# Destination windows padded to whole groups of four tiles, so that the collect phase accumulates each group in PSUM and adds it once

A Trainium2 kernel in raw Bass, reviewed for correctness before it was run.

## The reference

~~~python
import numpy as np
import jax
import jax.numpy as jnp
def _softmax(x, axis=-1):
    return jax.nn.softmax(x, axis=axis)
def _gelu(x):
    return jax.nn.gelu(x, approximate=True)
def _silu(x):
    return jax.nn.silu(x)
def _sigmoid(x):
    return jax.nn.sigmoid(x)
def _layernorm(x, axis=-1, eps=1e-05):
    m = jnp.mean(x, axis=axis, keepdims=True)
    v = jnp.var(x, axis=axis, keepdims=True)
    return (x - m) / jnp.sqrt(v + eps)
def _scatter_add(tgt, idx, src, axis=0):
    return tgt.at[idx].add(src)
def _segment_sum(src, seg, n):
    return jax.ops.segment_sum(src, seg, n)
kernel_name = 'mk_gnn_resnorm_d2_gnn_r8_6a9ec3'
def setup_inputs(seed: int=0):
    np.random.seed(seed)
    _w = jnp.asarray
    def _rec_inputs():
        import jax
        import jax.numpy as jnp
        _gk = jax.random.key(seed)
        x = -0.000202 + 1 * jax.random.normal(jax.random.fold_in(_gk, 1), (6250, 128), jnp.float32)
        src = jax.random.randint(jax.random.fold_in(_gk, 2), (100000,), 0, 6250, jnp.int32)
        dst = jnp.minimum((6250 * jax.random.uniform(jax.random.fold_in(_gk, 3), (100000,)) ** 2.0).astype(jnp.int32), 49999)
        _o = jnp.argsort(dst, stable=True)
        src = src[_o]
        dst = dst[_o]
        edge_attr_2 = 0.000279007 + 1.00013 * jax.random.normal(jax.random.fold_in(_gk, 11), (100000, 2), jnp.float32)
        edge_attr_8 = 0.000398945 + 1.00003 * jax.random.normal(jax.random.fold_in(_gk, 12), (100000, 8), jnp.float32)
        return (x, src, dst, edge_attr_2, edge_attr_8)
    x, src, dst, edge_attr_2, edge_attr_8 = _rec_inputs()
    def _L0_gnn_setup():
        import jax, jax.numpy as jnp
        import numpy as np
        N = 6250
        E = 100000
        F = 128
        H = 8
        D = F // H
        key = jax.random.key(seed)
        ks = jax.random.split(key, 12)
        s = 0.02
        return {'node_features': jax.random.normal(ks[0], (N, F), dtype=jnp.float32), 'edge_index': jax.random.randint(ks[1], (2, E), 0, N, dtype=jnp.int32), 'attention_mask': jax.random.normal(ks[2], (E, H), dtype=jnp.float32), 'Wq': jax.random.normal(ks[3], (F, F), dtype=jnp.float32) * s, 'bq': jnp.zeros((F,), dtype=jnp.float32), 'Wk': jax.random.normal(ks[4], (F, F), dtype=jnp.float32) * s, 'bk': jnp.zeros((F,), dtype=jnp.float32), 'Wv': jax.random.normal(ks[5], (F, F), dtype=jnp.float32) * s, 'bv': jnp.zeros((F,), dtype=jnp.float32), 'Wo': jax.random.normal(ks[6], (F, F), dtype=jnp.float32) * s, 'bo': jnp.zeros((F,), dtype=jnp.float32)}
    _L0_gnn_all = _L0_gnn_setup()
    _L0_gnn_in = {k: v for k, v in _L0_gnn_all.items() if k in ('Wq', 'bq', 'Wk', 'bk', 'Wv', 'bv', 'Wo', 'bo')}
    del _L0_gnn_all
    def _L1_gnn_setup():
        import jax, jax.numpy as jnp
        import numpy as np
        N_NODES = 6250
        N_EDGES = 75000
        IN_NF = 128
        OUT_NF = 128
        HID = 128
        IN_EF = 2
        def _linear_params(key, fan_in, fan_out):
            kw, kb = jax.random.split(key)
            bound = 1.0 / np.sqrt(fan_in)
            W = jax.random.uniform(kw, (fan_in, fan_out), minval=-bound, maxval=bound, dtype=jnp.float32)
            b = jax.random.uniform(kb, (fan_out,), minval=-bound, maxval=bound, dtype=jnp.float32)
            return (W, b)
        key = jax.random.key(seed)
        ks = jax.random.split(key, 8)
        x = jax.random.normal(ks[0], (N_NODES, IN_NF), dtype=jnp.float32)
        edge_features = jax.random.normal(ks[1], (N_EDGES, IN_EF), dtype=jnp.float32)
        edge_idx = jax.random.randint(ks[2], (2, N_EDGES), 0, N_NODES, dtype=jnp.int64 if jax.config.jax_enable_x64 else jnp.int32)
        eW1, eb1 = _linear_params(ks[3], IN_NF * 2 + IN_EF, HID)
        eW2, eb2 = _linear_params(ks[4], HID, HID)
        nW1, nb1 = _linear_params(ks[5], HID + IN_NF, HID)
        nW2, nb2 = _linear_params(ks[6], HID, OUT_NF)
        return {'x': x, 'edge_features': edge_features, 'edge_idx': edge_idx, 'eW1': eW1, 'eb1': eb1, 'eW2': eW2, 'eb2': eb2, 'nW1': nW1, 'nb1': nb1, 'nW2': nW2, 'nb2': nb2}
    _L1_gnn_all = _L1_gnn_setup()
    _L1_gnn_in = {k: v for k, v in _L1_gnn_all.items() if k in ('eW1', 'eb1', 'eW2', 'eb2', 'nW1', 'nb1', 'nW2', 'nb2')}
    del _L1_gnn_all
    return {'x': x, 'src': src, 'dst': dst, 'edge_attr_2': edge_attr_2, 'edge_attr_8': edge_attr_8, 'L0_gnn_Wq': _L0_gnn_in['Wq'], 'L0_gnn_bq': _L0_gnn_in['bq'], 'L0_gnn_Wk': _L0_gnn_in['Wk'], 'L0_gnn_bk': _L0_gnn_in['bk'], 'L0_gnn_Wv': _L0_gnn_in['Wv'], 'L0_gnn_bv': _L0_gnn_in['bv'], 'L0_gnn_Wo': _L0_gnn_in['Wo'], 'L0_gnn_bo': _L0_gnn_in['bo'], 'L1_gnn_eW1': _L1_gnn_in['eW1'], 'L1_gnn_eb1': _L1_gnn_in['eb1'], 'L1_gnn_eW2': _L1_gnn_in['eW2'], 'L1_gnn_eb2': _L1_gnn_in['eb2'], 'L1_gnn_nW1': _L1_gnn_in['nW1'], 'L1_gnn_nb1': _L1_gnn_in['nb1'], 'L1_gnn_nW2': _L1_gnn_in['nW2'], 'L1_gnn_nb2': _L1_gnn_in['nb2']}
def reference(x, src, dst, edge_attr_2, edge_attr_8, L0_gnn_Wq, L0_gnn_bq, L0_gnn_Wk, L0_gnn_bk, L0_gnn_Wv, L0_gnn_bv, L0_gnn_Wo, L0_gnn_bo, L1_gnn_eW1, L1_gnn_eb1, L1_gnn_eW2, L1_gnn_eb2, L1_gnn_nW1, L1_gnn_nb1, L1_gnn_nW2, L1_gnn_nb2):
    import jax
    import jax.numpy as jnp
    def _L0_gnn_ref(node_features, edge_index, attention_mask, Wq, bq, Wk, bk, Wv, bv, Wo, bo):
        import jax, jax.numpy as jnp
        import numpy as np
        N = 6250
        E = 100000
        F = 128
        H = 8
        D = F // H
        src, dest = (edge_index[0], edge_index[1])
        q = (node_features @ Wq.T + bq).reshape(N, H, D)
        k = (node_features @ Wk.T + bk).reshape(N, H, D)
        v = (node_features @ Wv.T + bv).reshape(N, H, D)
        scores = jnp.sum(q[src] * k[dest], axis=-1) / jnp.sqrt(jnp.float32(D))
        scores = scores + attention_mask
        seg_max = jax.ops.segment_max(scores, src, num_segments=N)
        ex = jnp.exp(scores - seg_max[src])
        seg_sum = jax.ops.segment_sum(ex, src, num_segments=N)
        weights = ex / seg_sum[src]
        weighted = v[src] * weights[:, :, None]
        out = jax.ops.segment_sum(weighted, dest, num_segments=N)
        out = out.reshape(N, F)
        return out @ Wo.T + bo
    def _L1_gnn_ref(x, edge_features, edge_idx, eW1, eb1, eW2, eb2, nW1, nb1, nW2, nb2):
        import jax, jax.numpy as jnp
        import numpy as np
        N_NODES = 6250
        N_EDGES = 75000
        IN_NF = 128
        OUT_NF = 128
        HID = 128
        IN_EF = 2
        def _linear_params(key, fan_in, fan_out):
            kw, kb = jax.random.split(key)
            bound = 1.0 / np.sqrt(fan_in)
            W = jax.random.uniform(kw, (fan_in, fan_out), minval=-bound, maxval=bound, dtype=jnp.float32)
            b = jax.random.uniform(kb, (fan_out,), minval=-bound, maxval=bound, dtype=jnp.float32)
            return (W, b)
        row, col = (edge_idx[0], edge_idx[1])
        edge_in = jnp.concatenate([x[row], x[col], edge_features], axis=-1)
        h = jax.nn.silu(edge_in @ eW1 + eb1)
        edge_feat = jax.nn.silu(h @ eW2 + eb2)
        agg = jax.ops.segment_sum(edge_feat, row, num_segments=x.shape[0])
        node_in = jnp.concatenate([x, agg], axis=-1)
        out = jax.nn.silu(node_in @ nW1 + nb1) @ nW2 + nb2
        return out
    edge_index = jnp.stack([src, dst])
    x = _layernorm(x + _L0_gnn_ref(x, edge_index, edge_attr_8, L0_gnn_Wq, L0_gnn_bq, L0_gnn_Wk, L0_gnn_bk, L0_gnn_Wv, L0_gnn_bv, L0_gnn_Wo, L0_gnn_bo), axis=-1)
    x = _layernorm(x + _L1_gnn_ref(x, edge_attr_2, edge_index, L1_gnn_eW1, L1_gnn_eb1, L1_gnn_eW2, L1_gnn_eb2, L1_gnn_nW1, L1_gnn_nb1, L1_gnn_nW2, L1_gnn_nb2), axis=-1)
    return x
_drawn_inputs = setup_inputs
def setup_inputs(seed=0):
    import zlib
    import numpy as np
    out = dict(_drawn_inputs(seed))
    spreads = {'L0_gnn_bq': (0.0, 0.8),
     'L0_gnn_bk': (0.0, 0.8),
     'L0_gnn_bv': (0.0, 0.1),
     'L0_gnn_bo': (0.0, 0.1)}
    factors = {'edge_attr_2': 8.0,
     'edge_attr_8': 3.83,
     'L0_gnn_Wq': 8.0,
     'L0_gnn_Wk': 8.0,
     'L0_gnn_Wv': 3.018,
     'L1_gnn_eb1': 4.234,
     'L1_gnn_nb1': 4.889}
    for name, (base, spread) in spreads.items():
        noise = np.random.default_rng([zlib.crc32(name.encode()), seed]).standard_normal(out[name].shape)
        drawn = base * np.exp(spread * noise) if base else spread * noise
        out[name] = jnp.asarray(drawn.astype(out[name].dtype))
    for name, factor in factors.items():
        out[name] = (out[name] * factor).astype(out[name].dtype)
    return out
~~~

## The kernel before

This version passed the check below.

Parts that the change does not touch are left out, as marked.

~~~python
from contextlib import ExitStack
import concourse.bass as bass
from concourse import mybir
ALU = mybir.AluOpType
ACT = mybir.ActivationFunctionType
AX_X = mybir.AxisListType.X
F32 = mybir.dt.float32
BF16 = mybir.dt.bfloat16
I32 = mybir.dt.int32
P = 128
N = 6250
E = 100000
F = 128
H = 8
D = F // H
NW = -(-N // P)
NP = NW * P
LAST = N - (NW - 1) * P
EL = 125
ET = E // EL
G = 4
NT = -(-(E // P + NW) // (2 * G)) * 2 * G
SLOTS = NT * P
PAIRS = NT // (2 * G)
R = 16
C_ATTR, C_DST, C_SL, C_DL, C_ROW = 8, 10, 11, 12, 13
CW = 132
NOROW = float(1 << 20)
BIG = float(2 ** 100)
EPS = 1e-5
PG = 8
PB = ET // PG
EC = 10
RF = NT // 16
CF = 8
class Ctx:
    pass
def semaphores(nc, stack, names):
    return [stack.enter_context(nc.semaphore(n)) for n in names.split()]
# ... lines 40 to 50 left out
def constants(c):
    nc, k = c.nc, c.stack
    sb = lambda n, s, d: k.enter_context(nc.sbuf_tensor(n, s, d))
    c.iota = sb("iota", [P, P], F32)
    c.ident = sb("ident", [P, P], F32)
    c.identb = sb("identb", [P, P], BF16)
    c.bigid = sb("bigid", [P, P], BF16)
    c.tri = sb("tri", [P, P], BF16)
    c.ones = sb("ones", [P, P], BF16)
    c.mtab = sb("mtab", [P, NW * H], F32)
    c.dtab = sb("dtab", [P, NW * H], F32)
    c.win = {s: sb("win_" + s, [1, NT], I32) for s in ("src", "dst")}
    (s_set,) = semaphores(nc, c.sems, "const_set")
    with ExitStack() as t:
        ii = t.enter_context(nc.sbuf_tensor("iota_int", [P, P], I32))
        with nc.Block() as block:
            @block.gpsimd
            def _(pool):
                pool.iota(ii[:, :], pattern=[[1, P]], base=0, channel_multiplier=0).then_inc(s_set, 1)
                pool.memset(c.ident[:, :], 0.0).then_inc(s_set, 1)
                pool.memset(c.identb[:, :], 0.0).then_inc(s_set, 1)
                pool.memset(c.bigid[:, :], 0.0).then_inc(s_set, 1)
                pool.memset(c.tri[:, :], 1.0).then_inc(s_set, 1)
                pool.memset(c.ones[:, :], 1.0).then_inc(s_set, 1)
                pool.wait_ge(s_set, 6)
                pool.tensor_copy(c.iota[:, :], ii[:, :])
# ... lines 77 to 81 left out
def split_table(c, name):
    nc = c.nc
    s_part, s_rest = semaphores(nc, c.sems, f"{name}_part {name}_rest")
    with nc.Block() as block:
        @block.vector
        def _(dve):
            for j in range(3):
                dve.tensor_copy(c.tab[:, j, :], c.work[:, :]).then_inc(s_part, 1)
                if j < 2:
                    dve.wait_ge(s_part, j + 1)
                    dve.tensor_tensor(c.work[:, :], c.work[:, :], c.tab[:, j, :], ALU.subtract).then_inc(s_rest, 1)
                    dve.wait_ge(s_rest, j + 1)
SIDES = ("src", "dst")
def load_edges(c, a, e):
    nc = c.nc
    s_def, s_ids, s_in, s_win, s_lane = semaphores(nc, c.sems, "defaults_set ids_in edges_in window_of lane_of")
    c.s_rfill, c.s_cfill = semaphores(nc, c.stack, "records_filled contributions_filled")
    s_zero, s_rcopy = semaphores(nc, c.sems, "fill_zeroed record_parts")
    with nc.Block() as block:
# ... lines 101 to 114 left out
        def _(sp):
            sp.wait_ge(s_def, 8)
            for s in SIDES:
                sp.dma_start(e.ids[s][0:EL, :], a[s].rearrange("(p t) -> p t", p=EL)).then_inc(s_ids, 16)
            sp.dma_start(e.attr[0:EL, :], a["edge_attr_2"].rearrange("(p t) c -> p (t c)", p=EL)).then_inc(s_in, 16)
            sp.dma_start(e.mask[0:EL, :], a["edge_attr_8"].rearrange("(p t) c -> p (t c)", p=EL)).then_inc(s_in, 16)
            for j in range(NT // RF):
                sp.dma_start(c.rec_dram[:, j * RF * R:(j + 1) * RF * R],
                             c.rfill[:, :, :].rearrange("p t r -> p (t r)")).then_inc(c.s_rfill, 16)
            for j in range(NT // CF):
                sp.dma_start(c.row_dram[:, j * CF * CW:(j + 1) * CF * CW],
                             c.fill[:, :, :].rearrange("p t r -> p (t r)")).then_inc(c.s_cfill, 16)
        @block.vector
        def _(dve):
            dve.wait_ge(s_ids, 32)
            for n, s in enumerate(SIDES):
                dve.tensor_scalar(e.tmpi[:, n, :], e.ids[s][:, :], 7, None, ALU.arith_shift_right).then_inc(s_win, 1)
                dve.wait_ge(s_win, 2 * n + 1)
                dve.tensor_copy(e.hi[s][:, :], e.tmpi[:, n, :]).then_inc(s_win, 1)
                dve.wait_ge(s_win, 2 * n + 2)
                dve.tensor_scalar(e.tmpi[:, n, :], e.ids[s][:, :], P - 1, None, ALU.bitwise_and).then_inc(s_lane, 1)
                dve.wait_ge(s_lane, 2 * n + 1)
                col = C_SL if s == "src" else C_DL
                dve.tensor_copy(e.rec[:, :, col], e.tmpi[:, n, :]).then_inc(s_lane, 1)
            dve.tensor_copy(e.rec[:, :, C_DST], e.ids["dst"][:, :]).then_inc(s_rcopy, 1)
        @block.scalar
        def _(act):
            act.wait_ge(s_in, 32)
            act.activation(e.rec[:, :, 0:H], e.mask[:, :].rearrange("p (t h) -> p t h", h=H), ACT.Copy).then_inc(s_rcopy, 1)
            act.activation(e.rec[:, :, C_ATTR:C_ATTR + 2], e.attr[:, :].rearrange("p (t h) -> p t h", h=2),
# ... lines 145 to 148 left out
def count_windows(c, e):
    nc = c.nc
    s_oh0, s_oh1, s_mm0, s_mm1, s_sum, s_step, s_turn, s_past, s_row = semaphores(
        nc, c.sems, "count_onehot0 count_onehot1 counted0 counted1 window_sums base_step ends_turned tile_past tile_windows")
    s_oh, s_mm = (s_oh0, s_oh1), (s_mm0, s_mm1)
    (s_z, s_io) = semaphores(nc, c.sems, "zero_set tile_iota")
    with ExitStack() as t:
        sb = lambda n, s, d: t.enter_context(nc.sbuf_tensor(n, s, d))
# ... lines 157 to 164 left out
        one = sb("one_f", [P, NW], F32)
        past = sb("past", [P, 2, NT], BF16)
        tio = sb("tile_io", [P, NT], F32)
        tii = sb("tile_ii", [P, NT], I32)
        ps_c = [t.enter_context(nc.psum_tensor(f"ps_count{n}", [P, 512], F32)) for n in range(2)]
        ps_e = t.enter_context(nc.psum_tensor("ps_ends", [P, 512], F32))
        ps_w = [t.enter_context(nc.psum_tensor(f"ps_win{n}", [P, 512], F32)) for n in range(4)]
        IT = ET // EC
        HT = NT // 2
        with nc.Block() as block:
            @block.gpsimd
            def _(pool):
                pool.memset(zero[:, :], 0.0).then_inc(s_z, 1)
                pool.memset(one[:, :], 1.0).then_inc(s_z, 1)
                pool.memset(endc[:, :], 1e9).then_inc(s_z, 1)
                pool.iota(tii[:, :], pattern=[[1, NT]], base=0, channel_multiplier=0).then_inc(s_io, 1)
                pool.wait_ge(s_io, 1)
                pool.tensor_copy(tio[:, :], tii[:, :]).then_inc(s_io, 1)
            @block.vector
            def _(dve):
                def one_hot(i, n, first):
                    if not first:
                        dve.wait_ge(s_mm[n], i)
                    windows_onehot(dve, c, e, SIDES[n], i * EC, EC, oh[:, n]).then_inc(s_oh[n], 1)
                for n in range(2):
                    one_hot(0, n, True)
# ... lines 191 to 193 left out
                for n in range(2):
                    dve.wait_ge(s_mm[n], IT + 1)
                    dve.tensor_reduce(cnt[:, n, :], ps_c[n][:, 0:EC * NW].rearrange("p (j w) -> p w j", w=NW),
                                      AX_X, ALU.add).then_inc(s_sum, 1)
                dve.wait_ge(s_sum, 2)
                dve.wait_ge(s_z, 3)
                steps = [0]
                def step(ins):
                    steps[0] += 1
                    ins.then_inc(s_step, 1)
                    dve.wait_ge(s_step, steps[0])
                step(dve.tensor_scalar(cnti[:, :, :], cnt[:, :, :], float(P - 1), None, ALU.add))
                step(dve.tensor_scalar(cnti2[:, :, :], cnti[:, :, :], 7, None, ALU.arith_shift_right))
                step(dve.tensor_copy(til[:, :, :], cnti2[:, :, :]))
                for n in range(2):
                    step(dve.tensor_tensor_scan(ends[:, n, :], one[:, :], til[:, n, :], 0.0, ALU.mult, ALU.add))
                step(dve.tensor_tensor(til[:, :, :], ends[:, :, :], til[:, :, :], ALU.subtract))
                for n in range(2):
                    step(dve.tensor_scalar(e.run[SIDES[n]][:, 0, :], til[:, n, :], float(P), None, ALU.mult))
                dve.wait_ge(s_turn, 2)
                for n in range(2):
                    step(dve.tensor_copy(endc[0:NW, n:n + 1], ps_e[0:NW, n * P:n * P + 1]))
                dve.wait_ge(s_io, 2)
                for n in range(2):
                    dve.tensor_scalar(past[:, n, :], tio[:, :], endc[:, n:n + 1], None, ALU.is_ge).then_inc(s_past, 1)
                for n in range(2):
                    for h in range(2):
                        dve.wait_ge(s_row, 2 * n + h + 1)
                        dve.tensor_scalar(c.win[SIDES[n]][0:1, h * HT:(h + 1) * HT], ps_w[2 * n + h][0:1, 0:HT],
                                          float(NW - 1), None, ALU.min)
            @block.tensor
            def _(pe):
                pe.wait_ge(s_z, 3)
                for n in range(2):
                    pe.matmul(ps_c[n][:, 0:EC * NW], c.ones[:, :], zero[:, 0:EC * NW], start=True, stop=False)
                with pe.Fori(0, IT) as i:
                    for n in range(2):
                        pe.wait_ge(s_oh[n], i + 1)
                        pe.matmul(ps_c[n][:, 0:EC * NW], c.ones[:, :], oh[:, n].rearrange("p j w -> p (j w)"),
                                  start=False, stop=False, skip_group_check=True).then_inc(s_mm[n], 1)
                for n in range(2):
                    pe.matmul(ps_c[n][:, 0:EC * NW], c.ones[:, :], zero[:, 0:EC * NW], start=False,
                              stop=True).then_inc(s_mm[n], 1)
                pe.wait_ge(s_step, 5)
                for n in range(2):
                    pe.transpose(ps_e[0:NW, n * P:(n + 1) * P], ends[:, n, :], c.ident[:, :]).then_inc(s_turn, 1)
                for n in range(2):
                    pe.wait_ge(s_past, n + 1)
                    for h in range(2):
                        pe.matmul(ps_w[2 * n + h][:, 0:HT], c.ones[:, :], past[:, n, h * HT:(h + 1) * HT],
                                  start=True, stop=True).then_inc(s_row, 1)
def place_and_project(c, e, a):
    nc = c.nc
    names = ("place_onehot before after_start masked slot running slot_int slot_lane slot_tile lane_part "
             "row_of rec_slot row_index")
    (s_oh, s_cum, s_add, s_msk, s_slot, s_run, s_int, s_lane, s_tile, s_lp, s_row, s_rec, s_idx) = semaphores(
        nc, c.sems, names)
    s_sent = semaphores(nc, c.stack, "records_sent0 records_sent1")
    (s_turn, s_init) = semaphores(nc, c.sems, "scatter_turn place_init")
    s_x = semaphores(nc, c.sems, "x_in0 x_in1")
    s_kout = semaphores(nc, c.sems, "k_out0 k_out1")
    s_w, s_one, s_mm, s_q, s_k, s_v, s_vturn, s_qp, s_qr, s_tab = semaphores(
        nc, c.sems, "w_in one_set qkv_ready q_read k_read v_read v_turn q_part q_rest q_table")
    IT = ET // PG
    LOT = 4
    with ExitStack() as t:
        sb = lambda n, s, d: t.enter_context(nc.sbuf_tensor(n, s, d))
# ... lines 261 to 279 left out
        ps = {s: [t.enter_context(nc.psum_tensor(f"ps_before_{s}{b}", [P, 512], F32)) for b in range(2)]
              for s in SIDES}
        psx = [t.enter_context(nc.psum_tensor(f"ps_qkv{b}", [P, 512], F32)) for b in range(2)]
        with nc.Block() as block:
            @block.sync
            def _(sp):
                for j, (m, v) in enumerate((("WqT", "bq"), ("WkT", "bk"), ("WvT", "bv"))):
                    sp.dma_start(w[:, j * F:(j + 1) * F], a[m]).then_inc(s_w, 16)
                    sp.dma_start(bias[:, j * F:(j + 1) * F], a[v].rearrange("(o n) -> o n", o=1)).then_inc(s_w, 16)
                def load(win, n, cols=P):
                    wait_count(sp, s_mm, win - 1)
                    sp.dma_start(xt[:, n, 0:cols], a["xT"][:, bass.ds(win * P, cols)]).then_inc(s_x[n], 16)
                def store(win, n):
# ... lines 293 to 300 left out
                store(NW - 3, 0)
                load(NW - 1, 0, LAST)
                store(NW - 2, 1)
                store(NW - 1, 0)
                sp.wait_ge(s_kout[0], 16 * (NW // 2 + 1))
                sp.wait_ge(s_kout[1], 16 * (NW // 2))
                sp.wait_ge(c.s_cfill, 16 * (NT // CF))
            @block.vector
            def _(dve):
                dve.wait_ge(s_init, 4)
                def one_hots(g, half):
                    wait_count(dve, s_cum, 2 * (g - 1))
                    wait_count(dve, s_msk, 2 * (g - 1))
                    for s in SIDES:
                        windows_onehot(dve, c, e, s, g * PG, PG, oh[s][:, half, 0:PG]).then_inc(s_oh, 1)
                def query_part(win, j):
                    src = qt[:, win_half[0], :] if j == 0 else qr[:, j - 1, :]
# ... lines 318 to 320 left out
                    else:
                        dve.wait_ge(s_qr, 2 * win + j)
                    dve.tensor_copy(qp[:, j, :], src).then_inc(s_qp, 1)
                def query_rest(win, j):
                    src = qt[:, win_half[0], :] if j == 0 else qr[:, j - 1, :]
                    dve.wait_ge(s_qp, 3 * win + j + 1)
                    dve.tensor_tensor(qr[:, j, :], src, qp[:, j, :], ALU.subtract).then_inc(s_qr, 1)
                def query_table(win):
                    dve.wait_ge(s_qp, 3 * win + 3)
# ... lines 330 to 332 left out
                def place(g, half, win=None, ahead=True):
# ... lines 334 to 337 left out
                    for n, s in enumerate(SIDES):
# ... lines 339 to 341 left out
                        dve.tensor_tensor(cum[s][:, :, :], before[:, 0:PG * NW].rearrange("p (j w) -> p j w", w=NW),
                                          start.to_broadcast([P, PG, NW]), ALU.add).then_inc(s_add, 1)
                        dve.tensor_tensor(e.run[s][:, 1 - half, :], before[:, PG * NW:(PG + 1) * NW],
                                          e.run[s][:, half, :], ALU.add).then_inc(s_run, 1)
                        if win is not None:
                            query_rest(win, n)
                        dve.wait_ge(s_add, 2 * g + n + 1)
                        dve.tensor_tensor(cum[s][:, :, :], cum[s][:, :, :], oh[s][:, half, 0:PG],
                                          ALU.mult).then_inc(s_msk, 1)
                        if win is not None:
                            query_part(win, n + 1)
                        dve.wait_ge(s_msk, 2 * g + n + 1)
                        dve.tensor_reduce(slot[:, n, :], cum[s][:, :, :], AX_X, ALU.add).then_inc(s_slot, 1)
                    if win is not None:
                        query_table(win)
                    dve.wait_ge(s_slot, 2 * g + 2)
                    dve.wait_ge(s_run, 2 * g + 2)
                    dve.tensor_copy(sloti[:, :, :], slot[:, :, :]).then_inc(s_int, 1)
                    dve.wait_ge(s_int, g + 1)
                    dve.tensor_scalar(lane[:, :, :], sloti[:, :, :], P - 1, None, ALU.bitwise_and).then_inc(s_lane, 1)
                    dve.tensor_scalar(tile[:, :, :], sloti[:, :, :], 7, None, ALU.arith_shift_right).then_inc(s_tile, 1)
                    dve.wait_ge(s_lane, g + 1)
                    dve.tensor_scalar(lanef[:, :, :], lane[:, :, :], float(NT), norow[:, 0:1], ALU.mult,
                                      ALU.add).then_inc(s_lp, 1)
                    dve.wait_ge(s_lp, g + 1)
                    dve.wait_ge(s_tile, g + 1)
                    wait_count(dve, s_sent[half], 8 * PG * (g - half))
                    dve.tensor_tensor(idx[:, half, :], lanef[:, 0, :], tile[:, 0, :], ALU.add).then_inc(s_idx, 1)
                    dve.tensor_copy(out[:, half, :, :], e.rec[:, bass.ds(g * PG, PG), :]).then_inc(s_rec, 1)
                    dve.wait_ge(s_rec, g + 1)
                    dve.tensor_tensor(out[:, half, :, C_ROW], lanef[:, 1, :], tile[:, 1, :], ALU.add).then_inc(s_row, 1)
                    dve.wait_ge(s_row, g + 1)
                def lot(i, last=False):
                    for n in range(LOT):
                        win_half[0] = n // 2
# ... lines 377 to 384 left out
            def _(act):
                def window(win, n):
                    act.wait_ge(s_mm, win + 1)
                    wait_count(act, s_qp, 3 * (win - 1))
                    act.activation(qt[:, n, :], psx[n][:, 0:F], ACT.Copy, scale=0.25).then_inc(s_q, 1)
                    wait_count(act, s_kout[n], 8 * (win - n))
                    act.activation(kt[:, n, :], psx[n][:, F:2 * F], ACT.Copy).then_inc(s_k, 1)
                    act.activation(c.vals[:, bass.ds(win * F, F)], psx[n][:, 2 * F:3 * F], ACT.Copy).then_inc(s_v, 1)
                for n in range(2):
                    window(n, n)
# ... lines 395 to 399 left out
            def _(pe):
# ... lines 401 to 403 left out
                def project(win, n):
                    pe.wait_ge(s_x[n], 8 * (win - n) + 16)
                    wait_count(pe, s_v, win - 1)
                    pe.matmul(psx[n][:, 0:3 * F], one[:, :], bias[:, :], start=True, stop=False)
                    pe.matmul(psx[n][:, 0:3 * F], xt[:, n, :], w[:, :], start=False, stop=True).then_inc(s_mm, 1)
                def before(g, half):
                    for n, s in enumerate(SIDES):
                        pe.wait_ge(s_oh, 2 * g + n + 1)
                        wait_count(pe, s_run, 2 * (g - 1))
                        to = ps[s][half]
# ... lines 414 to 420 left out
                        ins.then_inc(s_cum, 1)
                def lot(i, last=False):
                    for n in range(LOT):
                        before(LOT * i + n, n % 2)
# ... lines 425 to 431 left out
            def _(pool):
                for s in SIDES:
                    pool.memset(oh[s][:, :, PG:PG + 1, :], 0.0).then_inc(s_init, 1)
                pool.iota(lanes[:, :], pattern=[[0, 1]], base=0, channel_multiplier=1).then_inc(s_init, 1)
                pool.memset(one[:, :], 1.0).then_inc(s_one, 1)
                pool.wait_ge(s_init, 3)
                pool.tensor_scalar(norow[:, :], lanes[:, :], float(EL), NOROW, ALU.is_ge, ALU.mult).then_inc(s_init, 1)
                pool.wait_ge(c.s_rfill, 16 * (NT // RF))
                def send(g, half):
                    pool.wait_ge(s_row, g + 1)
                    pool.wait_ge(s_idx, g + 1)
                    pool.sem_inc(s_turn, 1)
                    for j in range(PG):
                        pool.indirect_dma_start(
                            c.rec_rows, bass.IndirectOffsetOnAxis(ap=idx[:, half, j:j + 1], axis=0),
                            out[:, half, j, :], None, bounds_check=SLOTS - 1, oob_is_err=False).then_inc(s_sent[half], 16)
                with pool.Fori(0, IT // 2) as i:
                    for half in range(2):
# ... lines 450 to 452 left out
NG = NT // G
RING = 4
# ... lines 455 to 484 left out
def score(c):
# ... lines 486 to 492 left out
    GH = G * H
    with ExitStack() as t:
        sb = lambda n, s, d: t.enter_context(nc.sbuf_tensor(n, s, d))
# ... lines 496 to 507 left out
        psq = [t.enter_context(nc.psum_tensor(f"ps_q{b}", [P, 512], F32)) for b in range(2)]
        pst = t.enter_context(nc.psum_tensor("ps_oht", [P, 1024], BF16))
        psp = t.enter_context(nc.psum_tensor("ps_pt", [P, 1024], BF16))
        psm = [t.enter_context(nc.psum_tensor(f"ps_spread{b}", [P, 1024], F32)) for b in range(2)]
# ... lines 512 to 671 left out
def split_maximum(c, mt):
    nc = c.nc
    s_part, s_rest = semaphores(nc, c.sems, "max_part max_rest")
    with ExitStack() as t:
        rest = t.enter_context(nc.sbuf_tensor("max_rests", [P, NW, H], F32))
# ... lines 677 to 686 left out
LG = 4
LT = LG * G
LOTS = NT // LT
SW = 32
def exps(c):
# ... lines 692 to 696 left out
    with ExitStack() as t:
        sb = lambda n, s, d: t.enter_context(nc.sbuf_tensor(n, s, d))
# ... lines 699 to 708 left out
        pst = [t.enter_context(nc.psum_tensor(f"ps_ex_oht{b}", [P, 1024], BF16)) for b in range(2)]
        psm = [t.enter_context(nc.psum_tensor(f"ps_ex_m{b}", [P, 512], F32)) for b in range(2)]
        psd = t.enter_context(nc.psum_tensor("ps_sums", [P, 2048], F32))
        with nc.Block() as block:
# ... lines 713 to 784 left out
            def _(pe):
# ... lines 786 to 788 left out
                def turn(g, r, q):
                    if q == 0:
                        pe.wait_ge(s_oh, g + 1)
                    wait_count(pe, s_oht, LG * g + q - 1)
                    for k in range(G):
                        ins = pe.transpose(pst[q % 2][:, k * P:(k + 1) * P], oh[:, r, q * G + k, :], c.identb[:, :])
                    ins.then_inc(s_tr, 1)
                def maxima(g, r, q, win):
# ... lines 797 to 804 left out
                    ins.then_inc(s_m, 1)
                def sums(g, r, q, win):
                    if q == 0:
                        pe.wait_ge(s_part, 3 * (g + 1))
# ... lines 809 to 846 left out
def weigh(c):
    nc = c.nc
    names = "we_onehot we_turned we_onehot_t we_v we_index we_contrib we_lane"
    (s_oh, s_tr, s_oht, s_v, s_idx, s_con, s_lane) = semaphores(nc, c.sems, names)
    s_sent = semaphores(nc, c.stack, "we_sent0 we_sent1")
    s_turn, s_pad = semaphores(nc, c.sems, "we_scatter_turn we_padded")
    with ExitStack() as t:
        sb = lambda n, s, d: t.enter_context(nc.sbuf_tensor(n, s, d))
# ... lines 855 to 858 left out
        pst = t.enter_context(nc.psum_tensor("ps_we_oht", [P, 1024], BF16))
        psv = [t.enter_context(nc.psum_tensor(f"ps_v{b}", [P, 512], F32)) for b in range(2)]
        with nc.Block() as block:
            @block.gpsimd
            def _(pool):
                def scatter(g, b):
                    pool.wait_ge(s_con, g + 1)
                    pool.wait_ge(s_lane, g + 1)
                    pool.wait_ge(s_idx, g + 1)
                    pool.sem_inc(s_turn, 1)
                    for k in range(G):
                        pool.indirect_dma_start(c.row_rows, bass.IndirectOffsetOnAxis(ap=idx[:, b, k:k + 1], axis=0),
                                                con[:, b, k, :], None, bounds_check=SLOTS - 1, oob_is_err=False
                                                ).then_inc(s_sent[b], 16)
                pool.wait_ge(s_pad, 1)
                with pool.Fori(0, PAIRS) as i:
                    for b in range(2):
                        scatter(2 * i + b, b)
                for b in range(2):
                    pool.wait_ge(s_sent[b], 16 * G * PAIRS)
            @block.vector
            def _(dve):
                dve.memset(con[:, :, :, F + 1:CW], 0.0).then_inc(s_pad, 1)
                def front(g, b):
                    wait_count(dve, s_tr, g - 1)
                    lane_onehot(dve, c, c.rec[:, bass.ds(g * G, G), C_SL], oh[:, b]).then_inc(s_oh, 1)
                def middle(g, b):
                    wait_count(dve, s_sent[b], 8 * G * (g - b))
                    rec = c.rec[:, bass.ds(g * G, G), :]
                    dve.tensor_copy(idx[:, b, :], rec[:, :, C_ROW]).then_inc(s_idx, 1)
                    dve.tensor_copy(con[:, b, :, F], rec[:, :, C_DL]).then_inc(s_lane, 1)
                    dve.wait_ge(s_v, g + 1)
                    ex = c.sc[:, bass.ds(g * G * H, G * H)].rearrange("p (k h) -> p k h", h=H)
                    dve.tensor_tensor(con[:, b, :, 0:F].rearrange("p k (h d) -> p k h d", d=D),
                                      psv[b][:, :].rearrange("p (k h d) -> p k h d", h=H, d=D),
                                      ex.unsqueeze(3).to_broadcast([P, G, H, D]), ALU.mult).then_inc(s_con, 1)
                def pair(i, last):
                    for b in range(2):
# ... lines 897 to 917 left out
            def _(pe):
                def values(g, b):
                    win = load_windows(pe, c, c.pe_regs, "src", g)
                    pe.wait_ge(s_oh, g + 1)
                    wait_count(pe, s_oht, g)
                    for k in range(G):
# ... lines 924 to 933 left out
                    values(b, b)
                with pe.Fori(1, PAIRS) as i:
                    for b in range(2):
                        values(2 * i + b, b)
def collect(c):
    nc = c.nc
    s_oh, s_mm, s_add, s_z = semaphores(nc, c.sems, "co_onehot co_sums co_added co_zeroed")
    s_in = semaphores(nc, c.sems, "co_in0 co_in1 co_in2 co_in3")
    with ExitStack() as t:
        sb = lambda n, s, d: t.enter_context(nc.sbuf_tensor(n, s, d))
        cin = sb("co_rows", [P, RING, G, CW], F32)
        oh = sb("co_oh", [P, 2, G, P], F32)
        ps = [t.enter_context(nc.psum_tensor(f"ps_co{b}", [P, 512], F32)) for b in range(2)]
        with nc.Block() as block:
            @block.sync
            def _(sp):
                def load(g, r):
                    wait_count(sp, s_mm, g - RING + 1)
                    sp.dma_start(cin[:, r].rearrange("p k c -> p (k c)"),
                                 c.row_dram[:, bass.ds(g * G * CW, G * CW)]).then_inc(s_in[r], 16)
                each_group(sp, load)
            @block.vector
            def _(dve):
                dve.memset(c.vals[:, :], 0.0).then_inc(s_add, 1)
                def one_hot(g, r, k):
                    if k == 0:
                        dve.wait_ge(s_in[r], ring_count(g, r, 16))
                        wait_count(dve, s_mm, g - 1)
                    dve.tensor_scalar(oh[:, r % 2, k, :], c.iota[:, :], cin[:, r, k, F:F + 1], None,
                                      ALU.is_equal).then_inc(s_oh, 1)
                def add(g, r, k, win):
                    if k == 0:
                        dve.wait_ge(s_mm, g + 1)
                    dve.wait_ge(s_add, G * g + k + 1)
                    acc = c.vals[:, bass.ds(win[k] * P, P)]
                    dve.tensor_tensor(acc, acc, ps[r % 2][:, k * P:(k + 1) * P], ALU.add).then_inc(s_add, 1)
                def step(g, r):
                    ahead, ahead_r, any_ahead = group_at(g, r, 1)
                    before, before_r, any_before = group_at(g, r, -1)
                    win = load_windows(dve, c, c.dve_regs, "dst", before) if any_before else None
                    for k in range(G):
                        if any_before:
                            add(before, before_r, k, win)
                        if any_ahead:
                            one_hot(ahead, ahead_r, k)
                each_group(dve, step, lead=1, lag=1)
            @block.tensor
            def _(pe):
                def sums(g, r):
                    pe.wait_ge(s_oh, G * (g + 1))
                    wait_count(pe, s_add, G * (g - 1) + 1)
                    for k in range(G):
                        ins = pe.matmul(ps[r % 2][:, k * P:(k + 1) * P], cin[:, r, k, 0:F], oh[:, r % 2, k, :],
                                        start=True, stop=True)
                    ins.then_inc(s_mm, 1)
                each_group(pe, sums)
def each_window(eng, body):
    for b in range(2):
        body(b, b, 1)
    with eng.Fori(1, NW // 2) as i:
        for b in range(2):
            body(2 * i + b, b, i + 1)
# ... lines 996 to 998 left out
def nodes1(c, a):
# ... lines 1000 to 1007 left out
    with ExitStack() as t:
        sb = lambda n, s, d: t.enter_context(nc.sbuf_tensor(n, s, d))
# ... lines 1010 to 1024 left out
        pso = [t.enter_context(nc.psum_tensor(f"ps_o{b}", [P, 512], F32)) for b in range(2)]
        psx = [t.enter_context(nc.psum_tensor(f"ps_x{b}", [P, 512], F32)) for b in range(2)]
        psab = [t.enter_context(nc.psum_tensor(f"ps_ab{b}", [P, 512], F32)) for b in range(2)]
        with nc.Block() as block:
# ... lines 1029 to 1033 left out
            def _(sp):
# ... lines 1035 to 1038 left out
                sp.dma_start(b1[:, :], row_vector(a["eb1"], F)).then_inc(s_w, 16)
                def load(w, b, use):
                    wait_count(sp, s_res, w - 1)
                    rows = LAST if isinstance(w, int) and w == NW - 1 else P
# ... lines 1043 to 1063 left out
            def _(act):
                act.wait_ge(s_set, 2)
                def window(w, b, use):
                    wait_count(act, s_o, w - 1)
                    act.sem_inc(s_turn, 1)
                    act.activation(accs[:, b, :], c.vals[:, bass.ds(w * P, P)], ACT.Copy).then_inc(s_acc, 1)
                    act.wait_ge(s_mv, w + 1)
                    wait_count(act, s_rstd, w)
# ... lines 1072 to 1122 left out
def attribute_parts(c, a, parts, weights):
    nc = c.nc
    s_w, s_part, s_rest, s_wp, s_sel, s_z = semaphores(nc, c.sems, "ap_w ap_part ap_rest ap_wp ap_sel ap_zeroed")
    K = 9 * 2 * G
    with ExitStack() as t:
        sb = lambda n, s, d: t.enter_context(nc.sbuf_tensor(n, s, d))
# ... lines 1129 to 1176 left out
def edges(c, a):
# ... lines 1178 to 1184 left out
    K = 9 * 2 * G
    with ExitStack() as t:
        sb = lambda n, s, d: t.enter_context(nc.sbuf_tensor(n, s, d))
# ... lines 1188 to 1202 left out
        pst = t.enter_context(nc.psum_tensor("ps_ed_oht", [P, 1024], BF16))
        psa = t.enter_context(nc.psum_tensor("ps_ed_att", [P, 1024], BF16))
        psz = [t.enter_context(nc.psum_tensor(f"ps_z{b}", [P, 512], F32)) for b in range(2)]
        pso = [t.enter_context(nc.psum_tensor(f"ps_ed_o{b}", [P, 512], F32)) for b in range(2)]
        pss = [t.enter_context(nc.psum_tensor(f"ps_ed_s{b}", [P, 512], F32)) for b in range(2)]
# ... lines 1208 to 1336 left out
def nodes2(c, a, out):
# ... lines 1338 to 1342 left out
    with ExitStack() as t:
        sb = lambda n, s, d: t.enter_context(nc.sbuf_tensor(n, s, d))
# ... lines 1345 to 1358 left out
        psh = [t.enter_context(nc.psum_tensor(f"ps_h{b}", [P, 512], F32)) for b in range(2)]
        pso = [t.enter_context(nc.psum_tensor(f"ps_n2o{b}", [P, 512], F32)) for b in range(2)]
        with nc.Block() as block:
# ... lines 1362 to 1366 left out
            def _(sp):
# ... lines 1368 to 1371 left out
                sp.dma_start(b2[:, :], row_vector(a["nb2"], F)).then_inc(s_w, 16)
                def load(w, b):
                    wait_count(sp, s_res, w - 1)
                    sp.dma_start(xr[:, b, :], c.x1_dram[bass.ds(w * P, P), :]).then_inc(s_x[b], 16)
# ... lines 1376 to 1392 left out
            def _(pe):
                pe.wait_ge(s_w, 80)
                def window(w, b, use):
                    wait_count(pe, s_hid, w - 1)
                    cols = bass.ds(w * P, P)
                    pe.matmul(psh[b][:, 0:P], wx[:, :], c.x1t[:, cols], start=True, stop=False)
                    pe.matmul(psh[b][:, 0:P], wa[:, :], c.vals[:, cols], start=False, stop=True).then_inc(s_pre, 1)
                    pe.wait_ge(s_hid, w + 1)
                    wait_count(pe, s_res, w - 1)
                    pe.matmul(pso[b][:, 0:F], hid[:, b, :], w2[:, :], start=True, stop=True).then_inc(s_o, 1)
                each_window(pe, window)
            @block.scalar
# ... lines 1405 to 1416 left out
            def _(dve):
                dve.wait_ge(s_w, 80)
                def window(w, b, use):
                    dve.wait_ge(s_x[b], 16 * use)
                    dve.wait_ge(s_o, w + 1)
                    wait_count(dve, s_y, w)
                    dve.tensor_tensor(res[:, :], pso[b][:, 0:F], xr[:, b, :], ALU.add).then_inc(s_res, 1)
                    dve.wait_ge(s_res, w + 1)
                    dve.tensor_tensor(res[:, :], res[:, :], b2[:, :], ALU.add).then_inc(s_sum, 1)
                    dve.wait_ge(s_sum, w + 1)
                    normalise(dve, c, w, res, stats, mv, std, rstd, (s_st, s_mv, s_std, s_rstd, s_dturn))
                    wait_count(dve, s_out[b], 16 * (use - 1))
                    dve.tensor_scalar(y[:, b, :], res[:, :], mv[:, 0:1], rstd[:, 0:1], ALU.subtract,
                                      ALU.mult).then_inc(s_y, 1)
                each_window(dve, window)
def clear_semaphores(c, sems):
# ... lines 1433 to 1438 left out
def program(nc, a, out, upto="all", dbg=None):
    with ExitStack() as stack:
        c = Ctx()
        c.nc, c.stack = nc, stack
        dram = lambda n, s: nc.dram_tensor(n, s, F32, kind="Internal").ap()
        c.k_dram = dram("k_rows_dram", [NP, F])
        c.b_dram = dram("b_rows_dram", [NP, F])
        c.x1_dram = dram("x1_rows_dram", [NP, F])
        c.rec_dram = dram("records_dram", [P, NT * R])
        c.rec_rows = c.rec_dram.rearrange("p (t r) -> (p t) r", r=R)
        c.row_dram = dram("contributions_dram", [P, NT * CW])
        c.row_rows = c.row_dram.rearrange("p (t r) -> (p t) r", r=CW)
        c.pe_regs = [nc.tensor.alloc_register(f"pe_window{k}") for k in range(2 * G)]
        c.more_pe_regs = [nc.tensor.alloc_register(f"pe_window_b{k}") for k in range(2 * G)]
        c.dve_regs = [nc.vector.alloc_register(f"dve_window{k}") for k in range(2 * G)]
        sb = lambda st, n, s, d: st.enter_context(nc.sbuf_tensor(n, s, d))
        with Epoch() as c.sems:
# ... lines 1456 to 1497 left out
def kernel(**inputs):
# ... lines 1499 to 1507 left out
    for name, v in given.items():
        v = np.ascontiguousarray(v)
        arrays[f"in_{name}_dram"] = v
        a[name] = nc.dram_tensor(f"in_{name}_dram", v.shape, mybir.dt.from_np(v.dtype), kind="ExternalInput").ap()
    out = nc.dram_tensor("out_dram", (N, F), F32, kind="ExternalOutput").ap()
# ... lines 1513 to 1516 left out
~~~

## The change

Each destination window now starts on a multiple of `G * P` = 512 slots, so the four tiles of any collect group belong to one window. The collect phase can then chain its four matmuls into one PSUM accumulation and add the result to `c.vals` once per group, with a single window register. One `lane_onehot` instruction replaces four one-hot instructions. The contribution buffer gets its own tile count, `NTD`, and source-side layouts keep `NT`.

~~~diff
--- before.py
+++ after.py
@@ -20,8 +20,9 @@
 ET = E // EL
 G = 4
 NT = -(-(E // P + NW) // (2 * G)) * 2 * G
 SLOTS = NT * P
+NTD = -(-(E // (G * P) + NW) // 4) * 4 * G
 PAIRS = NT // (2 * G)
 R = 16
 C_ATTR, C_DST, C_SL, C_DL, C_ROW = 8, 10, 11, 12, 13
 CW = 132
@@ -58,9 +59,9 @@
     c.tri = sb("tri", [P, P], BF16)
     c.ones = sb("ones", [P, P], BF16)
     c.mtab = sb("mtab", [P, NW * H], F32)
     c.dtab = sb("dtab", [P, NW * H], F32)
-    c.win = {s: sb("win_" + s, [1, NT], I32) for s in ("src", "dst")}
+    c.win = {"src": sb("win_src", [1, NT], I32), "dst": sb("win_dst", [1, NTD // G], I32)}
     (s_set,) = semaphores(nc, c.sems, "const_set")
     with ExitStack() as t:
         ii = t.enter_context(nc.sbuf_tensor("iota_int", [P, P], I32))
         with nc.Block() as block:
@@ -120,9 +121,9 @@
             sp.dma_start(e.mask[0:EL, :], a["edge_attr_8"].rearrange("(p t) c -> p (t c)", p=EL)).then_inc(s_in, 16)
             for j in range(NT // RF):
                 sp.dma_start(c.rec_dram[:, j * RF * R:(j + 1) * RF * R],
                              c.rfill[:, :, :].rearrange("p t r -> p (t r)")).then_inc(c.s_rfill, 16)
-            for j in range(NT // CF):
+            for j in range(NTD // CF):
                 sp.dma_start(c.row_dram[:, j * CF * CW:(j + 1) * CF * CW],
                              c.fill[:, :, :].rearrange("p t r -> p (t r)")).then_inc(c.s_cfill, 16)
         @block.vector
         def _(dve):
@@ -167,11 +168,13 @@
         tio = sb("tile_io", [P, NT], F32)
         tii = sb("tile_ii", [P, NT], I32)
         ps_c = [t.enter_context(nc.psum_tensor(f"ps_count{n}", [P, 512], F32)) for n in range(2)]
         ps_e = t.enter_context(nc.psum_tensor("ps_ends", [P, 512], F32))
-        ps_w = [t.enter_context(nc.psum_tensor(f"ps_win{n}", [P, 512], F32)) for n in range(4)]
+        ps_w = [t.enter_context(nc.psum_tensor(f"ps_win{n}", [P, 512], F32)) for n in range(3)]
         IT = ET // EC
         HT = NT // 2
+        UNIT = (P, G * P)
+        PIECES = ((0, 0, HT), (0, HT, HT), (1, 0, NTD // G))
         with nc.Block() as block:
             @block.gpsimd
             def _(pool):
                 pool.memset(zero[:, :], 0.0).then_inc(s_z, 1)
@@ -201,27 +204,28 @@
                 def step(ins):
                     steps[0] += 1
                     ins.then_inc(s_step, 1)
                     dve.wait_ge(s_step, steps[0])
-                step(dve.tensor_scalar(cnti[:, :, :], cnt[:, :, :], float(P - 1), None, ALU.add))
-                step(dve.tensor_scalar(cnti2[:, :, :], cnti[:, :, :], 7, None, ALU.arith_shift_right))
+                for n in range(2):
+                    step(dve.tensor_scalar(cnti[:, n, :], cnt[:, n, :], float(UNIT[n] - 1), None, ALU.add))
+                    step(dve.tensor_scalar(cnti2[:, n, :], cnti[:, n, :], UNIT[n].bit_length() - 1, None,
+                                           ALU.arith_shift_right))
                 step(dve.tensor_copy(til[:, :, :], cnti2[:, :, :]))
                 for n in range(2):
                     step(dve.tensor_tensor_scan(ends[:, n, :], one[:, :], til[:, n, :], 0.0, ALU.mult, ALU.add))
                 step(dve.tensor_tensor(til[:, :, :], ends[:, :, :], til[:, :, :], ALU.subtract))
                 for n in range(2):
-                    step(dve.tensor_scalar(e.run[SIDES[n]][:, 0, :], til[:, n, :], float(P), None, ALU.mult))
+                    step(dve.tensor_scalar(e.run[SIDES[n]][:, 0, :], til[:, n, :], float(UNIT[n]), None, ALU.mult))
                 dve.wait_ge(s_turn, 2)
                 for n in range(2):
                     step(dve.tensor_copy(endc[0:NW, n:n + 1], ps_e[0:NW, n * P:n * P + 1]))
                 dve.wait_ge(s_io, 2)
                 for n in range(2):
                     dve.tensor_scalar(past[:, n, :], tio[:, :], endc[:, n:n + 1], None, ALU.is_ge).then_inc(s_past, 1)
-                for n in range(2):
-                    for h in range(2):
-                        dve.wait_ge(s_row, 2 * n + h + 1)
-                        dve.tensor_scalar(c.win[SIDES[n]][0:1, h * HT:(h + 1) * HT], ps_w[2 * n + h][0:1, 0:HT],
-                                          float(NW - 1), None, ALU.min)
+                for j, (n, at, size) in enumerate(PIECES):
+                    dve.wait_ge(s_row, j + 1)
+                    dve.tensor_scalar(c.win[SIDES[n]][0:1, at:at + size], ps_w[j][0:1, 0:size], float(NW - 1), None,
+                                      ALU.min)
             @block.tensor
             def _(pe):
                 pe.wait_ge(s_z, 3)
                 for n in range(2):
@@ -233,16 +237,15 @@
                                   start=False, stop=False, skip_group_check=True).then_inc(s_mm[n], 1)
                 for n in range(2):
                     pe.matmul(ps_c[n][:, 0:EC * NW], c.ones[:, :], zero[:, 0:EC * NW], start=False,
                               stop=True).then_inc(s_mm[n], 1)
-                pe.wait_ge(s_step, 5)
+                pe.wait_ge(s_step, 7)
                 for n in range(2):
                     pe.transpose(ps_e[0:NW, n * P:(n + 1) * P], ends[:, n, :], c.ident[:, :]).then_inc(s_turn, 1)
-                for n in range(2):
+                for j, (n, at, size) in enumerate(PIECES):
                     pe.wait_ge(s_past, n + 1)
-                    for h in range(2):
-                        pe.matmul(ps_w[2 * n + h][:, 0:HT], c.ones[:, :], past[:, n, h * HT:(h + 1) * HT],
-                                  start=True, stop=True).then_inc(s_row, 1)
+                    pe.matmul(ps_w[j][:, 0:size], c.ones[:, :], past[:, n, at:at + size],
+                              start=True, stop=True).then_inc(s_row, 1)
 def place_and_project(c, e, a):
     nc = c.nc
     names = ("place_onehot before after_start masked slot running slot_int slot_lane slot_tile lane_part "
              "row_of rec_slot row_index")
@@ -303,9 +306,9 @@
                 store(NW - 2, 1)
                 store(NW - 1, 0)
                 sp.wait_ge(s_kout[0], 16 * (NW // 2 + 1))
                 sp.wait_ge(s_kout[1], 16 * (NW // 2))
-                sp.wait_ge(c.s_cfill, 16 * (NT // CF))
+                sp.wait_ge(c.s_cfill, 16 * (NTD // CF))
             @block.vector
             def _(dve):
                 dve.wait_ge(s_init, 4)
                 def one_hots(g, half):
@@ -360,11 +363,12 @@
                     dve.wait_ge(s_int, g + 1)
                     dve.tensor_scalar(lane[:, :, :], sloti[:, :, :], P - 1, None, ALU.bitwise_and).then_inc(s_lane, 1)
                     dve.tensor_scalar(tile[:, :, :], sloti[:, :, :], 7, None, ALU.arith_shift_right).then_inc(s_tile, 1)
                     dve.wait_ge(s_lane, g + 1)
-                    dve.tensor_scalar(lanef[:, :, :], lane[:, :, :], float(NT), norow[:, 0:1], ALU.mult,
-                                      ALU.add).then_inc(s_lp, 1)
-                    dve.wait_ge(s_lp, g + 1)
+                    for n, tiles in enumerate((NT, NTD)):
+                        dve.tensor_scalar(lanef[:, n, :], lane[:, n, :], float(tiles), norow[:, 0:1], ALU.mult,
+                                          ALU.add).then_inc(s_lp, 1)
+                    dve.wait_ge(s_lp, 2 * g + 2)
                     dve.wait_ge(s_tile, g + 1)
                     wait_count(dve, s_sent[half], 8 * PG * (g - half))
                     dve.tensor_tensor(idx[:, half, :], lanef[:, 0, :], tile[:, 0, :], ALU.add).then_inc(s_idx, 1)
                     dve.tensor_copy(out[:, half, :, :], e.rec[:, bass.ds(g * PG, PG), :]).then_inc(s_rec, 1)
@@ -867,9 +871,9 @@
                     pool.wait_ge(s_idx, g + 1)
                     pool.sem_inc(s_turn, 1)
                     for k in range(G):
                         pool.indirect_dma_start(c.row_rows, bass.IndirectOffsetOnAxis(ap=idx[:, b, k:k + 1], axis=0),
-                                                con[:, b, k, :], None, bounds_check=SLOTS - 1, oob_is_err=False
+                                                con[:, b, k, :], None, bounds_check=NTD * P - 1, oob_is_err=False
                                                 ).then_inc(s_sent[b], 16)
                 pool.wait_ge(s_pad, 1)
                 with pool.Fori(0, PAIRS) as i:
                     for b in range(2):
@@ -936,8 +940,9 @@
                     for b in range(2):
                         values(2 * i + b, b)
 def collect(c):
     nc = c.nc
+    groups = NTD // G
     s_oh, s_mm, s_add, s_z = semaphores(nc, c.sems, "co_onehot co_sums co_added co_zeroed")
     s_in = semaphores(nc, c.sems, "co_in0 co_in1 co_in2 co_in3")
     with ExitStack() as t:
         sb = lambda n, s, d: t.enter_context(nc.sbuf_tensor(n, s, d))
@@ -950,44 +955,39 @@
                 def load(g, r):
                     wait_count(sp, s_mm, g - RING + 1)
                     sp.dma_start(cin[:, r].rearrange("p k c -> p (k c)"),
                                  c.row_dram[:, bass.ds(g * G * CW, G * CW)]).then_inc(s_in[r], 16)
-                each_group(sp, load)
+                each_group(sp, load, groups=groups)
             @block.vector
             def _(dve):
                 dve.memset(c.vals[:, :], 0.0).then_inc(s_add, 1)
-                def one_hot(g, r, k):
-                    if k == 0:
-                        dve.wait_ge(s_in[r], ring_count(g, r, 16))
-                        wait_count(dve, s_mm, g - 1)
-                    dve.tensor_scalar(oh[:, r % 2, k, :], c.iota[:, :], cin[:, r, k, F:F + 1], None,
-                                      ALU.is_equal).then_inc(s_oh, 1)
-                def add(g, r, k, win):
-                    if k == 0:
-                        dve.wait_ge(s_mm, g + 1)
-                    dve.wait_ge(s_add, G * g + k + 1)
-                    acc = c.vals[:, bass.ds(win[k] * P, P)]
-                    dve.tensor_tensor(acc, acc, ps[r % 2][:, k * P:(k + 1) * P], ALU.add).then_inc(s_add, 1)
+                def one_hots(g, r):
+                    dve.wait_ge(s_in[r], ring_count(g, r, 16))
+                    wait_count(dve, s_mm, g - 1)
+                    lane_onehot(dve, c, cin[:, r, :, F], oh[:, r % 2]).then_inc(s_oh, 1)
+                def add(g, r):
+                    dve.reg_load(c.dve_regs[0], c.win["dst"][0:1, bass.ds(g, 1)])
+                    win = dve.snap(c.dve_regs[0], min_val=0, max_val=NW - 1)
+                    dve.wait_ge(s_mm, g + 1)
+                    dve.wait_ge(s_add, g + 1)
+                    acc = c.vals[:, bass.ds(win * P, P)]
+                    dve.tensor_tensor(acc, acc, ps[r % 2][:, 0:P], ALU.add).then_inc(s_add, 1)
                 def step(g, r):
-                    ahead, ahead_r, any_ahead = group_at(g, r, 1)
-                    before, before_r, any_before = group_at(g, r, -1)
-                    win = load_windows(dve, c, c.dve_regs, "dst", before) if any_before else None
-                    for k in range(G):
-                        if any_before:
-                            add(before, before_r, k, win)
-                        if any_ahead:
-                            one_hot(ahead, ahead_r, k)
-                each_group(dve, step, lead=1, lag=1)
+                    for by, work in ((1, one_hots), (-1, add)):
+                        at, slot, there = group_at(g, r, by, groups)
+                        if there:
+                            work(at, slot)
+                each_group(dve, step, lead=1, lag=1, groups=groups)
             @block.tensor
             def _(pe):
                 def sums(g, r):
-                    pe.wait_ge(s_oh, G * (g + 1))
-                    wait_count(pe, s_add, G * (g - 1) + 1)
-                    for k in range(G):
-                        ins = pe.matmul(ps[r % 2][:, k * P:(k + 1) * P], cin[:, r, k, 0:F], oh[:, r % 2, k, :],
-                                        start=True, stop=True)
+                    pe.wait_ge(s_oh, g + 1)
+                    wait_count(pe, s_add, g)
+                    for k in range(G):
+                        ins = pe.matmul(ps[r % 2][:, 0:P], cin[:, r, k, 0:F], oh[:, r % 2, k, :],
+                                        start=(k == 0), stop=(k == G - 1))
                     ins.then_inc(s_mm, 1)
-                each_group(pe, sums)
+                each_group(pe, sums, groups=groups)
 def each_window(eng, body):
     for b in range(2):
         body(b, b, 1)
     with eng.Fori(1, NW // 2) as i:
@@ -1445,9 +1445,9 @@
         c.b_dram = dram("b_rows_dram", [NP, F])
         c.x1_dram = dram("x1_rows_dram", [NP, F])
         c.rec_dram = dram("records_dram", [P, NT * R])
         c.rec_rows = c.rec_dram.rearrange("p (t r) -> (p t) r", r=R)
-        c.row_dram = dram("contributions_dram", [P, NT * CW])
+        c.row_dram = dram("contributions_dram", [P, NTD * CW])
         c.row_rows = c.row_dram.rearrange("p (t r) -> (p t) r", r=CW)
         c.pe_regs = [nc.tensor.alloc_register(f"pe_window{k}") for k in range(2 * G)]
         c.more_pe_regs = [nc.tensor.alloc_register(f"pe_window_b{k}") for k in range(2 * G)]
         c.dve_regs = [nc.vector.alloc_register(f"dve_window{k}") for k in range(2 * G)]
~~~

## The check

The check is the build for the chip, then a run in the instruction-level simulator with its race detector on. The run must end, and the outputs must be finite and agree with the reference within bounds. The ways it can end:

A. it passes
B. a data race: two accesses to the same memory (SBUF, PSUM or DRAM) that nothing orders, a PSUM bank conflict among them
C. a semaphore race: a wait that different increments can meet, or an increment or clear that is not ordered with a wait and can change what the wait sees
D. deadlock or hang: instructions wait on each other for ever, whether the build finds the cycle, the simulator stops, or the run times out
E. NaN or inf turns up in an output or on the way
F. wrong values: finite, but they differ from the reference by more than the check allows
G. a read of memory that was never written or still holds another tile's data, or an access out of bounds
H. the build refuses the kernel: no space, an operand or instruction that the hardware rules do not allow, or a check of the builder such as low-precision accumulation
I. the chip stops the program with an error

## The review, before the run

**Sizes.** `NT` is 832. `NTD` is ceil((195 + 49)/4)·16 = 976 tiles, or 244 groups. The worst case of the sum of ceil(count/512) over 49 windows is floor((100000 + 49·511)/512) = 244, so every layout fits. 244 is 61 rounds of `RING`, and 976/`CF` gives 122 fill DMAs that cover all of `row_dram`.

**Window table.** The shift is `UNIT[n].bit_length() - 1`, which is 7 for 128 and 9 for 512. The step count before the scans is 2+2+1, and the scans make it 7, which matches `pe.wait_ge(s_step, 7)`. For side 1, `ends` counts groups, so `past[:, 1, 0:244]` compares group numbers. `PIECES` writes `win_src` at 0..415 and 416..831, and `win_dst` at 0..243. Both tables are fully written. `s_row` reaches 3 in PE order and the DVE waits for `j + 1`. The phase uses 2+1+3 = 6 PSUM banks, and 416 columns fit one bank.

**Row indices.** The destination start is `til * 512`, and tile and lane still come from `>> 7` and `& 127`. The row is lane·976 + tile, which matches `"p (t r) -> (p t) r"` on `[P, NTD * CW]`. The largest row is 124927, which is exact in fp32 and equal to `NTD * P - 1`. `NOROW` = 1048576 stays out of bounds. Source rows keep factor 832 and bound `SLOTS - 1`. `s_lp` now rises by two per trip, and `wait_ge(s_lp, 2 * g + 2)` follows that.

**Fill against scatter.** The wait `16 * (NTD // CF)` = 1952 equals the increments issued. It comes before the end of the placing phase, ahead of the scatter. Unused slots therefore hold the filled rows, not unwritten memory.

**Collect, PSUM banks.** `sums(g)` writes `ps[g % 2]`, last read by `add(g-2)`. The memset makes `s_add` 1, so `add(j)` makes it j+2. Hence `wait_count(pe, s_add, g)` means `add(g-2)` has finished. `add(g)` waits for `s_mm >= g + 1`, which the fourth matmul of the group sets. Its wait `s_add >= g + 1` orders it after the memset and after `add(g-1)`, including when both use the same window. Each buffer has its own 2 KiB bank. The accumulation flags are `start=(k == 0)`, `stop=(k == G - 1)`, so no other group opens inside one. This matches the Trainium skill's PSUM page, where the first matmul clears the bank's written bits and the later ones add.

**Collect, SBUF.** One-hot half g%2 is rewritten only after `s_mm >= g - 1`, so `sums(g-2)` is done. Ring slot r is reloaded after `s_mm >= g - 3`, so `sums(g-4)` is done. Those sums had waited for the one-hot that read column `F`. PE reaches the load through `s_oh`, which follows the DVE's `s_in[r]` wait.

**Progress.** In `step(g)` the DVE does `one_hots(g+1)`, which needs `s_mm >= g`, then `add(g-1)`, which needs the same. `sums(g-1)` needs `s_oh >= g` from the previous step and `s_add >= g-1` from `add(g-3)`. Both are already issued, so there is no cycle. The first steps (-1, 0, 1, 2) and the last ones (243, 244) close the same way.

**Dynamic access.** `win` is at most 48, so `ds(win * P, P)` ends at 6272 = `NP`. The load slice for group 243 ends at 128832 = 976·132. Register `dve_regs[0]` is reloaded per group but is read through `snap`.

**Numerics.** Four fp32 products are summed in PSUM before one fp32 add. Only the order of summation changes.

**Least trusted.** The bodies of `each_group`, `group_at` and `lane_onehot` are not shown. They must accept a group count and a strided `[P, G]` lane view. `exps` counts in lots of 16 tiles with the same ring style, and `weigh` calls `lane_onehot` on a similar strided view, so both look supported. The default `C_ROW` in `rfill` is also unseen; it must be `NOROW`, since a value of `SLOTS` would now be in bounds.

A 0.91, B 0.02, C 0.01, D 0.01, E 0.005, F 0.02, G 0.01, H 0.01, I 0.005.

Forecast: A.

## The result

The version passed the check.

## Which parts matter

Each of these was run through the same check:

- the change without its part at lines 212 to 244 (from `step(dve.tensor_scalar(e.run[SIDES[n]][:, 0, :], til[:, n, :], float(P`) of the kernel before: was refused by the build ("IndexError: slice (Some(0), Some(416), None) for dimension 1 is out of range [0, 244] for [1, 244] /   line 1515, in kernel: program(nc, a, out) /   line 1475, in program: count_windows(c, e)")
- the change without its part at lines 307 to 366 (from `sp.wait_ge(c.s_cfill, 16 * (NT // CF))`) of the kernel before: failed with a data race ("RaceCondition: Single-core race (core 0) / WRITE(contributions_dram) without proper synchronization with prior op WRITE(contributions_dram) that updates we_sent0 to 48, but this WRITE only waited on we_sent0 >= 0. Both are SDMA packets (numbered per (queue, engine) ring, over the whole run, in the order their producers registered them): prior is packet #1634 on SWDGE queue 0 (qPoolDynamic) engine 4; current is packet #1639 on SWDGE queue 0 (qPoolDynamic) engine 7: different SDMA engines of one queue, and nothing but a waited semaphore orders packets acro")
- the change without its part at lines 958 to 1449 (from `def one_hot(g, r, k):`) of the kernel before: was refused by the build ("IndexError: slice (Some(109824), Some(110880), None) for dimension 1 is out of range [0, 109824] for [128, 109824] /   line 1518, in kernel: program(nc, a, out) /   line 1477, in program: load_edges(c, a, e)")

## Why

The build, the race detector and the comparison all accepted this version. The new layout is used consistently by every printed reader and writer of the contribution buffer and of the destination window table.

**Row address of a contribution.** `c.row_rows` views `[P, NTD * CW]` as `(p t)`, so a slot's row must be lane·976 + tile. The loop `for n, tiles in enumerate((NT, NTD)):` gives 832 to the source side and 976 to the destination side. If the destination kept 832, lane l with tile 832 + x would share a row with lane l + 1 and tile x.

The run with lines 307 to 366 left out shows this. It reports "WRITE(contributions_dram) without proper synchronization with prior op WRITE(contributions_dram) that updates we_sent0 to 48". Both packets are on `qPoolDynamic`, so they are scatter writes and not the fill that SP issues. A shared row is the explanation that fits. That part also reverted the fill wait, but the message does not concern it.

**Fill against scatter.** `range(NTD // CF)` issues 122 fills, and `sp.wait_ge(c.s_cfill, 16 * (NTD // CF))` waits for all 1952 increments before the placing block ends. The old count, 1664, would leave 18 fills unwaited by that line; that slip alone was not run.

**Sizes.** `NTD` is 976, and the worst case of whole groups over 49 windows is 244, or 976 tiles. With lines 958 to 1449 left out, `row_dram` stays 109824 columns wide, and the build refuses the fill slice from 109824 to 110880. With lines 212 to 244 left out, the old code writes 416 columns into the 244-column `win_dst`, and the build refuses that as well.

**Window table.** Five steps now come before the scans (two adds, two shifts, one copy), and the scans are steps 6 and 7. `pe.wait_ge(s_step, 7)` therefore puts the transposes after both scans. A wait left at 5 would let them start before either scan; that alone was not run. The one in-range table write per entry of `PIECES` pairs with one `s_row` increment, in the same order on both engines.

**Lane products.** `s_lp` rises twice per trip, and `dve.wait_ge(s_lp, 2 * g + 2)` covers both. The old `g + 1` would be met at g = 0 before `lanef[:, 1, :]` was finished; not run alone.

**Collect.** The memset brings `s_add` to 1 and `add(j)` brings it to j + 2. `wait_count(pe, s_add, g)` therefore holds `sums(g)` until `add(g-2)` has read the same bank. `dve.wait_ge(s_mm, g + 1)` holds `add(g)` until the fourth matmul of the group, which alone carries the increment. `dve.wait_ge(s_add, g + 1)` orders each update of `c.vals` after the one before.

The accumulation is sound because all four tiles share a window. `UNIT = (P, G * P)` makes every destination start a multiple of 512, and the shift `UNIT[n].bit_length() - 1` is 9 there. With starts rounded to 128, a group could span two windows and be added to one of them, giving wrong values; not run.

**What is not settled.** The left-out run around `collect` stopped in `load_edges`, at the buffer size, so no run isolates the new semaphore counts or the start and stop flags. The passing run and the counting above carry that part. The bodies of `each_group`, `group_at` and `lane_onehot`, and the values in `c.fill` and `c.rfill`, are known only through the pass.

## On a chip

The simulator pass does not show whether fewer adds and one-hots make the kernel faster on a chip, since the larger contribution buffer also means more to fill and load; nothing shown measures this. The four-matmul accumulation should behave the same there, because the Trainium skill's PSUM page says the first matmul clears the bank's written bits and later ones add, and the code keeps one group open per bank.

## The review in hindsight

The review was right. Two steps decided it: the row check, "The row is lane·976 + tile, which matches `"p (t r) -> (p t) r"`", and the `s_add` count, "`wait_count(pe, s_add, g)` means `add(g-2)` has finished". A run with the placing part left out bore out the first. No run tested the second alone.

There is one small flaw in the progress paragraph. It says `sums(g-1)` needs `s_oh >= g` "from the previous step". That increment comes from `one_hots(g-1)`, which `step(g-2)` issues, and `add(g-3)` is in the same step. Both still lie before the waits of `step(g)`, so the conclusion stands.

The row section checked the layout and the largest row but did not say that a stride smaller than the tile count makes two slots share a row. That is the hazard the left-out run exposed.

The doubt about the default `C_ROW` was fair, and the passing run gives no sign of padding rows landing in bounds.

## What to carry to other kernels

When one of two layouts that shared a constant gets its own size, follow that size through every user: the allocation, the fill count and its wait, the index stride, the bounds check, the lookup table and the loop length. Check that the stride of a flattened index is at least the range of its inner part. Here the old stride led to a race between two scatter writes, while the old writes to the smaller table and the old buffer size were refused by the build. When one instruction becomes several, or several become one, recount the semaphore values of every wait on it.
